# A change to a kernel

A Trainium2 kernel in raw Bass. Each change is traced through the code before it is run; then its result is given, and at the end why.

## The inputs

From the reference program:

~~~python
kernel_name = 'mk_pixart_seq_d4_seqx_r8_a600f9'
~~~

The reference program's inputs, by name, type and shape:

~~~text
x: float32 [8, 256, 128]
cond_1024: float32 [8, 128]
ctx_1024: float32 [8, 1601, 128]
L0_xcond_W_mod: float32 [128, 768]
L0_xcond_b_mod: float32 [768]
L0_xcond_W_qkv: float32 [128, 384]
L0_xcond_b_qkv: float32 [384]
L0_xcond_W_proj: float32 [128, 128]
L0_xcond_b_proj: float32 [128]
L0_xcond_W_qc: float32 [128, 128]
L0_xcond_b_qc: float32 [128]
L0_xcond_W_kvc: float32 [128, 256]
L0_xcond_b_kvc: float32 [256]
L0_xcond_W_cproj: float32 [128, 128]
L0_xcond_b_cproj: float32 [128]
L0_xcond_W_mlp1: float32 [128, 512]
L0_xcond_b_mlp1: float32 [512]
L0_xcond_W_mlp2: float32 [512, 128]
L0_xcond_b_mlp2: float32 [128]
L1_xcond_ln1_w: float32 [256, 128]
L1_xcond_ln1_b: float32 [256]
L1_xcond_ln2_w: float32 [256, 128]
L1_xcond_ln2_b: float32 [256]
L1_xcond_ln3_w: float32 [256, 128]
L1_xcond_ln3_b: float32 [256]
L1_xcond_qkv_w: float32 [384, 128]
L1_xcond_sa_out_w: float32 [128, 128]
L1_xcond_q_w: float32 [128, 128]
L1_xcond_k_w: float32 [128, 128]
L1_xcond_v_w: float32 [128, 128]
L1_xcond_ca_out_w: float32 [128, 128]
L1_xcond_ffn_w1: float32 [512, 128]
L1_xcond_ffn_b1: float32 [512]
L1_xcond_ffn_w2: float32 [128, 512]
L1_xcond_ffn_b2: float32 [128]
L2_xcond_w_ada: float32 [128, 1152]
L2_xcond_b_ada: float32 [1152]
L2_xcond_w_qkv: float32 [128, 384]
L2_xcond_b_qkv: float32 [384]
L2_xcond_w_so: float32 [128, 128]
L2_xcond_b_so: float32 [128]
L2_xcond_w_q: float32 [128, 128]
L2_xcond_b_q: float32 [128]
L2_xcond_w_kv: float32 [128, 256]
L2_xcond_b_kv: float32 [256]
L2_xcond_w_co: float32 [128, 128]
L2_xcond_b_co: float32 [128]
L2_xcond_w_m1: float32 [128, 1024]
L2_xcond_b_m1: float32 [1024]
L2_xcond_w_m2: float32 [512, 128]
L2_xcond_b_m2: float32 [128]
L3_xcond_ln_gamma: float32 [128]
L3_xcond_ln_beta: float32 [128]
L3_xcond_Wq: float32 [128, 128]
L3_xcond_Wk: float32 [128, 128]
L3_xcond_Wv: float32 [128, 128]
L3_xcond_router_W: float32 [384, 3]
L3_xcond_router_b: float32 [3]
L3_xcond_e_w1: float32 [3, 384, 256]
L3_xcond_e_b1: float32 [3, 256]
L3_xcond_e_w2: float32 [3, 256, 128]
L3_xcond_e_b2: float32 [3, 128]
L3_xcond_gate_w1: float32 [384, 128]
L3_xcond_gate_b1: float32 [128]
L3_xcond_gate_w2: float32 [128, 128]
L3_xcond_gate_b2: float32 [128]
L3_xcond_out_w: float32 [128, 128]
L3_xcond_out_b: float32 [128]
~~~

## The kernel

This version passes the check below. Parts that the changes do not touch are left out, as marked.

~~~python
from contextlib import ExitStack
import numpy as np
import concourse.bass as bass
from concourse import mybir
F32 = mybir.dt.float32
FP8 = mybir.dt.float8e4
BF16 = mybir.dt.bfloat16
ALU = mybir.AluOpType
ACT = mybir.ActivationFunctionType
AX = mybir.AxisListType
P = 128
B, T, D = 8, 256, 128
TOK = B * T
S = 1601
NH, HD = 16, 8
G = 4
NG = NH // G
CH = 512
NC = TOK // CH
PARTS = 3
PAIRS = ((0, 0), (0, 1), (0, 2), (1, 0), (1, 1), (2, 0))
RUNS = ((0, 3), (3, 5), (5, 6))
GROUPS = len(PAIRS)
STACK = GROUPS * HD
MASK_ROWS = 4
MAX_ROW = STACK + MASK_ROWS
ROWS = MAX_ROW + PARTS
NQ = 4
NU = B * NG
VW = 16
WIN, SHIFT, TOPK = 64, 32, 16
CT = (S + P - 1) // P
C_SIZES = [min(P, S - j * P) for j in range(CT)]
C_CHUNKS = [(0, 401), (401, 400), (801, 400), (1201, 400)]
Q_AHEAD = 2
BIG = 1e30
HEAD_SCALE = HD ** -0.5
L_WEIGHTS = [
# ... lines 39 to 46 left out
L_VECS = [
# ... lines 48 to 55 left out
EPS = [1e-6, 1e-5, 1e-6, 1e-5]
MOD_SELF = [(1, 0, 2), (0, 1, None), (1, 0, 2)]
MOD_CROSS = [(None, None, None), (2, 3, None), (4, 3, 5)]
MOD_MLP = [(4, 3, 5), (4, 5, None), (7, 6, 8)]
def offsets(blocks):
    out, at = {}, 0
    for name, n in blocks:
        out[name] = at
        at += n
    return out, at
W_OFF = [offsets(w) for w in L_WEIGHTS]
V_OFF = [offsets(v) for v in L_VECS]
W_MAX = max(n for _, n in W_OFF)
V_MAX = max(n for _, n in V_OFF)
C_ONES, C_MEAN, C_ID = 0, 1, 2
N_CONST = 3
STARTED = ["a3_" + n for n in ("kv_mm", "k_out", "v_out", "av", "s_free", "exp", "out", "mt")]
class Signal:
    def __init__(self, sem):
        self.sem, self.base = sem, 0
    def at(self, n):
        return self.base + n
    def passed(self, n):
        self.base += n
class Program:
    def __init__(self, nc, ctx, io):
# ... lines 82 to 97 left out
        dram = lambda name, shape, dt: nc.dram_tensor(name, shape, dt, kind="Internal").ap()
# ... lines 99 to 101 left out
        self.kc_dram = dram("kc_dram", (2, NH // 2, 2, STACK, S), BF16)
        self.o_dram = dram("o_dram", (2, NG, P, T), F32)
        self.r_dram = dram("r_dram", (2, NH, T), F32)
        self.ctxn_dram = dram("ctxn_dram", (B, P, S), F32)
    def sb(self, name, shape, dt=F32, ctx=None):
        self.n_names += 1
        return (ctx or self.ctx).enter_context(self.nc.sbuf_tensor(f"{name}_{self.n_names}", shape, dt))
    def ps(self, name, shape, ctx, dt=F32):
        self.n_names += 1
        return ctx.enter_context(self.nc.psum_tensor(f"{name}_{self.n_names}", shape, dt))
    def sig(self, name):
        if name not in self.signals:
            self.signals[name] = Signal(self.ctx.enter_context(self.nc.semaphore(name)))
        return self.signals[name]
def part_rows(rows, cols):
    return rows[:, :, :, cols].rearrange("h f (d j) c -> (h f d) j c", j=GROUPS)
def store_q(sp, rows, cols, parts, signal):
    dst = part_rows(rows, cols)
    for i, (j0, j1) in enumerate(RUNS):
        n = j1 - j0
        src = parts[:, i:i + 1, :]
        sp.dma_start(dst[:, j0:j1, :], src.to_broadcast([P, n, src.shape[2]]) if n > 1 else src).then_inc(signal.sem, 16)
def store_k(sp, rows, cols, parts, signal):
    dst = part_rows(rows, cols)
    for j0, j1 in RUNS:
        sp.dma_start(dst[:, j0:j1, :], parts[:, 0:j1 - j0, :]).then_inc(signal.sem, 16)
def weight(p, layer, name, n=0):
    return p.w[:, W_OFF[layer][0][name] + n, :]
def vector(p, layer, name, n=0):
    at = V_OFF[layer][0][name] + n
    return p.vec[:, at:at + 1]
def stage_load(p, layer):
    nc, (w_off, n_w), (v_off, n_v) = p.nc, W_OFF[layer], V_OFF[layer]
    loaded, act_ready, mm_ready, mod_ready, rows_set = (p.sig(s) for s in ("w_loaded", "cact_ready", "mod_mm", "mod_ready", "rows_set"))
    n_mod = dict(L_WEIGHTS[layer]).get("mod", 0)
    n_dma = 2 + (5 if layer == 0 else 0)
    scale_slots = [] if layer == 3 else [m[layer][0] for m in (MOD_SELF, MOD_CROSS, MOD_MLP) if m[layer][0] is not None]
# ... lines 139 to 143 left out
        def _(sp):
            sp.dma_start(p.w[:, 0:n_w, :], p.io[f"w{layer}"]).then_inc(loaded.sem, 16)
            sp.dma_start(p.vec[:, 0:n_v], p.io[f"v{layer}"]).then_inc(loaded.sem, 16)
            for s in started:
                sp.sem_inc(s.sem, 1)
            if layer == 0:
                sp.dma_start(p.cond[:], p.io["cond"]).then_inc(loaded.sem, 16)
                sp.dma_start(p.const[:], p.io["const"]).then_inc(loaded.sem, 16)
                sp.dma_start(p.neg_id[:], p.io["neg_id"]).then_inc(loaded.sem, 16)
                sp.dma_start(p.id_bf[:], p.io["id_bf"]).then_inc(loaded.sem, 16)
                sp.dma_start(p.x[:], p.io["x"]).then_inc(loaded.sem, 16)
            sp.wait_ge(loaded.sem, loaded.at(16 * n_dma))
        if layer == 0:
            @block.gpsimd
            def _(pool):
                for hf in range(2):
                    nc.gpsimd.memset(p.q_st[64 * hf + 32:64 * hf + 64], 0.0).then_inc(rows_set.sem, 1)
                pool.wait_ge(rows_set.sem, rows_set.at(2))
        if n_mod:
            @block.scalar
            def _(act):
                act.wait_ge(loaded.sem, loaded.at(16 * n_dma))
                nc.scalar.activation(p.cact[:], p.cond[:], ACT.Copy if layer == 1 else ACT.Silu).then_inc(act_ready.sem, 1)
            @block.tensor
            def _(pe):
                pe.wait_ge(loaded.sem, loaded.at(16 * n_dma))
                pe.wait_ge(act_ready.sem, act_ready.at(1))
                for s in range(n_mod):
                    last = nc.tensor.matmul(mod_ps[:, s, :], weight(p, layer, "mod", s), p.cact[:], start=True, stop=True)
                last.then_inc(mm_ready.sem, 1)
            @block.vector
            def _(dve):
                if layer == 0:
                    for hf in range(2):
                        nc.vector.memset(p.k_flat[64 * hf + 32:64 * hf + 64], -1.0)
                dve.wait_ge(mm_ready.sem, mm_ready.at(1))
                bias = p.vec[:, v_off["mod"]:v_off["mod"] + n_mod]
                nc.vector.tensor_tensor(p.modv[:, 0:n_mod, :], mod_ps[:, 0:n_mod, :],
                                        bias[:, :, None].to_broadcast([P, n_mod, B]), ALU.add).then_inc(mod_ready.sem, 1)
                dve.wait_ge(mod_ready.sem, mod_ready.at(1))
                for s in scale_slots:
                    last = nc.vector.tensor_scalar(p.modv[:, s, :], p.modv[:, s, :], 1.0, None, ALU.add)
                last.then_inc(mod_ready.sem, 1)
# ... lines 187 to 193 left out
def stage_context_norm(p):
    nc = p.nc
    NT, LAST = (S + P - 1) // P, S % P
    names = ("cn_loaded", "cn_stats", "cn_aggr", "cn_ve", "cn_rstd", "cn_norm", "cn_turned", "cn_out", "cn_stored")
    loaded, stats_r, aggr_r, ve_r, rstd_r, norm_r, turned, out_r, stored = (p.sig(s) for s in names)
    NB = (NT + 3) // 4
# ... lines 200 to 226 left out
        def _(pool):
            for k in range(2):
                nc.gpsimd.memset(raw[:, k, NT - 1, :], 0.0).then_inc(loaded.sem, 1)
            nc.gpsimd.memset(p.va[:], 1.0).then_inc(loaded.sem, 1)
            pool.wait_ge(loaded.sem, loaded.at(3))
# ... lines 232 to 255 left out
        def _(pe):
            for b in range(B):
                pe.wait_ge(norm_r.sem, norm_r.at(b + 1))
                for q in range(NB):
                    n = b * NB + q
                    if n >= 4:
                        pe.wait_ge(out_r.sem, out_r.at(n - 3))
                    for j in range(4 * q, min(4 * q + 4, NT)):
                        last = nc.tensor.transpose(turn_ps[:, n % 4, j % 4, :], raw[:, b % 2, j, :], p.const[:, C_ID, :])
                    last.then_inc(turned.sem, 1)
        @block.scalar
        def _(act):
            for b in range(B):
                act.wait_ge(ve_r.sem, ve_r.at(2 * b + 2))
                nc.scalar.activation(rstd[:, b % 2, :], rv[:, b % 2, :], ACT.Sqrt).then_inc(rstd_r.sem, 1)
                if b >= 2:
                    act.wait_ge(p.sig(f"cn_stored{b % 2}").sem, p.sig(f"cn_stored{b % 2}").at(16 * (b // 2)))
                for q in range(NB):
                    n = b * NB + q
                    w = min(4, NT - 4 * q) * P
                    act.wait_ge(turned.sem, turned.at(n + 1))
                    nc.scalar.activation(out[:, b % 2, 4 * q * P:4 * q * P + w],
                                         turn_ps[:, n % 4, :, :].rearrange("p j c -> p (j c)")[:, 0:w], ACT.Copy).then_inc(out_r.sem, 1)
# ... lines 279 to 350 left out
    def wait_h(self, eng, c):
        eng.wait_ge(self.s["h"].sem, self.s["h"].at(2 * c + 2))
    def done(self):
        for n, k in self.totals.items():
            self.s[n].passed(k)
def mod_slot(p, layer, slot):
    if slot is None:
        return lambda b: None
    return lambda b: p.modv[:, slot, b:b + 1]
class OutProj:
    def __init__(self, p, ctx, layer, w, v, gate, banks):
        self.p, self.layer, self.w, self.v, self.gate, self.banks = p, layer, w, v, gate, banks
        self.biased = layer != 1
        self.res = p.sb("op_res", [P, NC, CH], F32, ctx)
        self.bias = p.sb("op_bias", [P, 1], F32, ctx)
        self.mm, self.read, self.bo, self.x_ready = (p.sig("op_" + n) for n in ("mm", "read", "bo", "x"))
    def pe(self, pe):
        nc, p = self.p.nc, self.p
        if self.biased:
            nc.tensor.matmul(self.banks[:, 0, 0:1], weight(p, self.layer, self.w), vector(p, self.layer, self.v),
                             start=True, stop=True).then_inc(self.mm.sem, 1)
        for c in range(NC):
            if c >= 2:
                pe.wait_ge(self.read.sem, self.read.at(c - 1))
            nc.tensor.matmul(self.banks[:, (c + 1) % 3, :], weight(p, self.layer, self.w), p.o_all[:, c * CH:(c + 1) * CH],
                             start=True, stop=True).then_inc(self.mm.sem, 1)
# ... lines 377 to 398 left out
    def wait_banks(self, eng):
        eng.wait_ge(self.read.sem, self.read.at(NC + 1))
    def done(self):
        self.mm.passed(NC + (1 if self.biased else 0))
        self.read.passed(NC + 1)
        self.x_ready.passed(NC)
def stage_project(p, layer):
# ... lines 406 to 410 left out
    NI = NC * len(whats)
    stepn = 2 if rope else 1
    NV = TOK // P // 4
    proj, pf, chain, parts, stored, v_mm, v_out, v_st, ones_r, tab = (
        p.sig("pj_" + s) for s in ("mm", "pf", "chain", "parts", "stored", "vmm", "vout", "vst", "ones", "tab"))
    PER = 7 if rope else 4
# ... lines 417 to 481 left out
        def _(pool):
            nc.gpsimd.memset(va[:], 1.0).then_inc(ones_r.sem, 1)
# ... lines 484 to 518 left out
def split_dve(nc, dve, chain, done, value, parts, ready):
    nc.vector.tensor_copy(parts[0], value).then_inc(chain.sem, 1)
    dve.wait_ge(chain.sem, chain.at(done + 1))
    nc.vector.tensor_tensor(value, value, parts[0], ALU.subtract).then_inc(chain.sem, 1)
    dve.wait_ge(chain.sem, chain.at(done + 2))
    nc.vector.tensor_copy(parts[1], value).then_inc(chain.sem, 1)
    dve.wait_ge(chain.sem, chain.at(done + 3))
    nc.vector.tensor_tensor(parts[2], value, parts[1], ALU.subtract).then_inc(ready.sem, 1)
class Onward:
    FIRST = (0, 1, 2, 5)
    OP, MEAN, VAR, DIAG, NORM, PROJ = range(6)
# ... lines 530 to 541 left out
        self.per = 2 if self.rope else 1
        self.s = {n: p.sig("n_" + n) for n in ("mean", "xc", "sq", "var", "rv", "rstd", "diag", "bc", "xn", "h")}
        self.s.update({n: p.sig("on_" + n) for n in ("bmm", "pchain", "pparts", "st0", "st", "loaded")})
        self.s.update(bias=p.sig("op_bo"), op=p.sig("op_mm"), res=p.sig("op_read"), x=p.sig("op_x"), proj=p.sig("pj_mm"), f=p.sig("pj_pf"),
                      dchain=p.sig("pj_chain"), dparts=p.sig("pj_parts"))
# ... lines 547 to 550 left out
    def waves(self, first, upto):
        for w in range(first, upto):
            for c in range(NC):
                k = w - self.FIRST[c]
                if 0 <= k < 6:
                    yield k, c
    ALL = FIRST[-1] + 6
    def pe(self, pe, ready, exps, ocopy):
        nc, p, s = self.p.nc, self.p, self.s
        if self.biased:
            nc.tensor.matmul(self.bank[:, 3, 0:1], weight(p, self.layer, "so"), vector(p, self.layer, "v"), start=True, stop=True).then_inc(s["bmm"].sem, 1)
        for k, c in self.waves(0, self.ALL):
# ... lines 563 to 568 left out
            elif k == self.MEAN:
                if c == 0:
                    pe.wait_ge(exps.sem, exps.at(2 * NU * 2))
                if c == 3:
                    pe.wait_ge(ocopy.sem, ocopy.at(NU))
                pe.wait_ge(s["x"].sem, s["x"].at(c + 1))
                nc.tensor.matmul(self.stat[:, c, :], p.const[:, C_MEAN, :], p.x[:, cols], start=True, stop=True).then_inc(s["mean"].sem, 1)
# ... lines 576 to 640 left out
    def dve_begin(self, dve):
        nc, p, s = self.p.nc, self.p, self.s
        if self.biased:
            dve.wait_ge(s["bmm"].sem, s["bmm"].at(1))
            nc.vector.tensor_tensor(self.bias[:], self.bank[:, 3, 0:1], vector(p, self.layer, "so"), ALU.add).then_inc(s["bias"].sem, 1)
        else:
            nc.vector.memset(self.bias[:], 0.0).then_inc(s["bias"].sem, 1)
        dve.wait_ge(s["bias"].sem, s["bias"].at(1))
        self.n_split = 0
# ... lines 650 to 682 left out
    def pool(self, pool, table):
        done = 0
        for c in (1, 2):
            done = self.split(pool, self.p.nc.gpsimd, self.s["pchain"], done, c, self.s["pparts"], table)
    def sp(self, sp, x_done, stores):
        p, s = self.p, self.s
        k_st = p.k_flat[:].rearrange("p (t h c) -> p t h c", t=NG, h=2)
        sp.wait_ge(x_done.sem, x_done.at(2 * NU * 2))
        for st in stores:
            sp.wait_ge(st.sem, st.at(96))
# ... lines 693 to 706 left out
    def done(self):
        for n, k in self.totals.items():
            self.s[n].passed(k)
class Plan:
    def __init__(self, cross, NT, NCH, KU, VU, lead, turn):
        self.cross, self.NT, self.NS, self.KU = cross, NT, 2 * G * NCH, KU
        self.last = NU * NT
        self.ring, self.items = [], {}
        self.at, self.nth, self.n_act, self.n_dve = {}, {}, 0, 0
        sent = 0
        for k in range(-1, self.last):
            mine = self.items[k] = []
            for b in range(1, B) if cross else [0]:
                mine += [("k", b, i) for i in range(KU) if k == self.k_step(b, i)]
                mine += [("v", b, i) for i in range(VU) if k == self.v_step(b, i)]
            upto = min(NU * self.NS, ((k + 1) * self.NS // NT + lead) // 2 * 2)
            while sent < upto:
                n, i = divmod(sent, self.NS)
                mine.append(("s", n, i))
                sent += 1
                if sent >= self.NS + turn and (sent - turn) % self.NS == 0:
                    mine.append(("m", (sent - turn) // self.NS - 1))
                if sent == NU * self.NS:
                    first = (sent - turn) // self.NS
                    mine += [("m", n) for n in range(first, NU)]
        for k in range(-1, self.last):
            for item in self.items[k]:
                self.at[item] = len(self.ring)
                self.ring.append(item)
    def k_step(self, b, i):
        if not self.cross:
            return (4 if self.KU == 8 else 8) * (i + 1)
        start = max(2, (b - 1) * NG * self.NT - 16)
        return start + 4 * i if self.KU == 4 else start + 6 * (i // 2) + 2 * (i % 2)
    def v_step(self, b, i):
        if not self.cross:
            return 36 + 4 * i
        return max(self.k_step(b, self.KU - 1) + 2, (b - 1) * NG * self.NT + 6) + 2 * i
    def count(self, on_act):
        for item in self.ring:
            if item[0] in on_act:
                self.nth[item] = self.n_act = self.n_act + 1
            else:
                self.nth[item] = self.n_dve = self.n_dve + 1
    def step_of(self, item):
        return next(k for k, items in self.items.items() if item in items)
def by_step(pairs):
    out = {}
    for it, what in pairs:
        out.setdefault(it, []).append(what)
    return out
def stage_attention(p, layer, kind):
    nc = p.nc
    cross = kind == "cross"
    topk = cross and layer == 2
    masked = layer == 2 and not cross
    rope = layer == 1
    biased = layer != 1
    NKEY = S if cross else T
    NT = (NKEY + P - 1) // P
    sizes = [min(P, NKEY - j * P) for j in range(NT)]
    chunks = C_CHUNKS if cross else [(0, T)]
    NCH = len(chunks)
    HQ = 2 * G
    KSTEP = 2 if rope else 1
    KU, VU = 4 * KSTEP, 4
    B0 = 1 if cross else 0
    ahead = range(1, B) if cross else [0]
    q_index = lambda b: b // NQ + (1 if not cross or b % NQ >= Q_AHEAD else 0)
    BANKS, XBANKS = 4, 3
    NPROB = 4 if topk else 5
    TAIL = 24
    if topk:
        lead, turn = HQ * NCH + 16, 8
    elif cross:
        lead, turn = HQ * NCH + 24, 10
    else:
        lead, turn = 32, 8
    plan = Plan(cross, NT, NCH, KU, VU, lead, turn)
    plan.count("kvms" if topk else "kvm")
    NS, END = plan.NS, plan.last
    ring, items = plan.ring, plan.items
    ctx_src = p.ctxn_dram if layer == 0 else p.io["ctxT"]
    g = {s: p.sig("at_" + s) for s in (
        ["init", "ring", "rout", "mx", "red", "m", "x", "exp", "av", "ocopy", "chain", "ctx", "tab", "kcp", "kp0", "kp1", "kst0", "kst1",
         "recip", "rs0", "rs1", "out", "zero", "t16"]
        + [f"{s}{i}" for s in ("k", "q", "v", "mrow", "ost") for i in range(4)] + [f"{s}{i}" for s in ("nl", "rl") for i in range(2)])}
    chain_at = by_step((plan.step_of(("s", n, NS - 1)), n) for n in range(NU))
    turned_at = by_step((plan.step_of(("m", n)), n) for n in range(NU))
    av_step = lambda s: s + (3 if s % NT == 0 and s else 2)
    values_at = by_step((av_step(s), s) for s in range(plan.last))
    unit_end = [av_step(n * NT + NT - 1) for n in range(NU)]
    ocopy_at = by_step((unit_end[n], n) for n in range(NU))
    ostore_at = by_step((unit_end[n] + 2, n) for n in range(NU))
    last_av = [unit_end[NG * b + NG - 1] for b in range(B)]
    nload_at = by_step((last_av[b] + 6, b) for b in range(B))
    recip_at = by_step((last_av[b] + 10, b) for b in range(B))
    rstore_at = by_step((last_av[b] + 10, b) for b in range(B))
    rload_at = by_step((last_av[b] + 14, b) for b in range(B))
    norm_at = by_step((last_av[b] + 16, b) for b in range(B))
    split_at = by_step((plan.step_of(("k", b, KSTEP * c + KSTEP - 1)), (b, c)) for b in ahead for c in range(4))
    kstore_at = by_step((k + 6, bc) for k, items in split_at.items() for bc in items)
    kload_at = by_step((max((n - NG + 1) * NT + 3, plan.k_step(n // NG, KU - 1) + 8), n) for n in range(NG, NU)) if cross else {}
    ctx_at = by_step((plan.v_step(b - 1, VU - 1) + 2, b) for b in range(2, B)) if cross else {}
    bload_at = by_step((-1 if b < 2 else (b - 2) * NG * NT, b) for b in range(Q_AHEAD if cross else 0, B))
    with ExitStack() as ctx:
        NKB = 4
        NVB = 2 if cross else 4
        q_st = p.sb("q_masked", [P, NQ, NH // 2, T], BF16, ctx) if masked else p.q_st
        k_st = p.k_flat[:, 0:2 * NG * S].rearrange("p (t h c) -> p t h c", t=NG, h=2) if cross else \
            p.k_flat[:, 0:NKB * 2 * NG * T].rearrange("p (t h c) -> p t h c", t=NKB * NG, h=2)
        slot_of = (lambda n: n % NG) if cross else (lambda n: n % (NKB * NG))
        va = p.va if cross else p.sb("va_self", [P, NVB, NT, NH, VW], F32, ctx)
        prob = p.sb("prob", [P, NPROB, G * T], F32, ctx)
        o_sb = p.sb("o_sb", [P, NG, T], F32, ctx)
        num = p.sb("num", [P, 2, T], F32, ctx)
        den = p.sb("den", [P, 2, T // HD], F32, ctx)
        rden = p.sb("rden", [P, 2, T], F32, ctx)
        mpart = p.sb("mpart", [P, 4, HQ, 8 if topk else NCH], F32, ctx)
        mtmp = p.sb("mtmp", [P, HQ], F32, ctx)
        mx = p.sb("mx", [P, 4, HQ], F32, ctx)
        mp = p.sb("mp", [P, 4, 2, PARTS, G], BF16, ctx)
        mT = p.sb("mT", [2 * PARTS * G, 4, P], BF16, ctx)
        zero = p.sb("zero", [1, 512], BF16, ctx)
        ctx_t = p.sb("ctx_t", [P, S], F32, ctx)
        kf = p.sb("kf", [P, 2, KSTEP, 401], F32, ctx)
        k3 = p.sb("k3", [P, 2, PARTS, 401], BF16, ctx)
        table = None
        if rope:
            table = p.sb("table", [P, 2, S], F32, ctx)
        if topk:
            s_sb = p.sb("s_sb", [P, 4, S], F32, ctx)
            un = p.sb("un", [P, 2, HQ, S], FP8, ctx)
            m8b = p.sb("m8b", [P, 2, 8], F32, ctx)
        ring_ps = p.ps("ring", [P, BANKS, 512], ctx)
# ... lines 842 to 845 left out
        def place(i):
            rest, hf = divmod(i, 2)
            rest, c = divmod(rest, NCH)
            pl, qt = divmod(rest, 2)
            return pl, hf, qt, c, hf * G + pl * 2 + qt
        def tile_nth(n, i):
            rest, hf = divmod(i, 2)
            return n * HQ + rest // NCH * 2 + hf
        def split_k(eng, ops, chain, done, b, c):
# ... lines 855 to 879 left out
        def _(sp):
# ... lines 881 to 884 left out
                        sp.dma_start(q_st[rows, par], p.io["qmask"][:, None, :].to_broadcast([MASK_ROWS, NH // 2, T])).then_inc(g["init"].sem, 16)
                    sp.dma_start(k_st[rows].rearrange("r t h c -> r (t h) c"), p.io["kmask"][:, None, :].to_broadcast([MASK_ROWS, NKB * NH // 2, T])).then_inc(g["init"].sem, 16)
            def load_q(b):
                if b >= NQ:
                    sp.wait_ge(g["x"].sem, g["x"].at(2 * (b - NQ + 1) * NG * NT))
                for hf in range(2):
                    sp.dma_start(q_st[64 * hf:64 * hf + STACK, b % NQ], p.q_dram[:, hf, :, b * T:(b + 1) * T].rearrange("h r c -> r h c")).then_inc(g[f"q{b % NQ}"].sem, 16)
            def load_k_self(b):
                if b >= NKB:
                    sp.wait_ge(g["x"].sem, g["x"].at(2 * (b - NKB + 1) * NG * NT))
                for hf in range(2):
                    dst = k_st[64 * hf:64 * hf + STACK, NG * (b % NKB):NG * (b % NKB) + NG].rearrange("r t h c -> r (t h) c")
                    sp.dma_start(dst, p.k_dram[:, hf, :, b * T:(b + 1) * T].rearrange("h r c -> r h c")).then_inc(g[f"k{b % NKB}"].sem, 16)
            def load_v(b):
                if b >= NVB:
                    sp.wait_ge(g["av"].sem, g["av"].at((b - NVB + 1) * NG * NT))
                sp.dma_start(va[:, b % NVB].rearrange("p j h w -> p j (h w)"), p.v_dram[b]).then_inc(g[f"v{b % NVB}"].sem, 16)
            def load_ctx(b):
                if b >= 2:
                    sp.wait_ge(g["ring"].sem, g["ring"].at(plan.at["v", b - 1, VU - 1] + 1))
                sp.dma_start(ctx_t[:], ctx_src[b]).then_inc(g["ctx"].sem, 16)
            def store_keys(b, c):
                c0, w = C_CHUNKS[c]
                sp.wait_ge(g[f"kp{c % 2}"].sem, g[f"kp{c % 2}"].at(2 * (b - B0) + c // 2 + 1))
                store_k(sp, p.kc_dram[b % 2], slice(c0, c0 + w), k3[:, c % 2, :, 0:w], g[f"kst{c % 2}"])
            def load_k(n):
                b, t = divmod(n, NG)
                sp.wait_ge(g["x"].sem, g["x"].at(2 * (n - NG + 1) * NT))
                for k in range(2):
                    sp.wait_ge(g[f"kst{k}"].sem, g[f"kst{k}"].at(96 * b))
                for hf in range(2):
                    src = p.kc_dram[b % 2, 2 * t:2 * t + 2, hf].rearrange("h r c -> r h c")
                    sp.dma_start(k_st[64 * hf:64 * hf + STACK, t], src).then_inc(g[f"k{t}"].sem, 16)
            def max_rows(n):
                b, t = divmod(n, NG)
                sp.wait_ge(g["rout"].sem, g["rout"].at(plan.nth["m", n]))
                for hf in range(2):
                    sp.dma_start(q_st[64 * hf + MAX_ROW:64 * hf + ROWS, b % NQ, 2 * t:2 * t + 2, :], mT[12 * hf:12 * hf + 12, n % 4]).then_inc(g[f"mrow{n % 4}"].sem, 16)
            def store_o(n):
                b, t = divmod(n, NG)
                sp.wait_ge(g["ocopy"].sem, g["ocopy"].at(n + 1))
                sp.dma_start(p.o_dram[b % 2, t], o_sb[:, t]).then_inc(g[f"ost{t}"].sem, 16)
            def load_o(b):
                for t in range(NG):
                    sp.wait_ge(g[f"ost{t}"].sem, g[f"ost{t}"].at(16 * (b + 1)))
                if b >= 2:
                    sp.wait_ge(g["out"].sem, g["out"].at(b - 1))
                sums = p.o_dram[b % 2].rearrange("t (k r) c -> (t k) r c", k=G)
                sp.dma_start(num[:, b % 2], sums[:, 0:HD, :]).then_inc(g[f"nl{b % 2}"].sem, 16)
                sp.dma_start(den[:, b % 2], sums[:, HD, :]).then_inc(g[f"nl{b % 2}"].sem, 16)
            def store_r(b):
                sp.wait_ge(g["recip"].sem, g["recip"].at(b + 1))
                sp.dma_start(p.r_dram[b % 2], den[:, b % 2]).then_inc(g[f"rs{b % 2}"].sem, 16)
            def load_r(b):
                sp.wait_ge(g[f"rs{b % 2}"].sem, g[f"rs{b % 2}"].at(16 * (b // 2 + 1)))
                sp.dma_start(rden[:, b % 2], p.r_dram[b % 2][:, None, :].to_broadcast([NH, HD, T])).then_inc(g[f"rl{b % 2}"].sem, 16)
            for b in bload_at.get(-1, []):
                load_q(b)
                load_k_self(b)
                load_v(b)
            load_ctx(B0)
            if rope:
                sp.dma_start(table[:], p.io["rope"]).then_inc(g["tab"].sem, 16)
            for k in range(-1, END + TAIL):
                for n in turned_at.get(k, []):
                    max_rows(n)
                if k >= 0:
                    for b in bload_at.get(k, []):
                        load_q(b)
                        if not cross:
                            load_k_self(b)
                            load_v(b)
                    for b, c in kstore_at.get(k, []):
                        store_keys(b, c)
                    for n in kload_at.get(k, []):
                        load_k(n)
                    for b in ctx_at.get(k, []):
                        load_ctx(b)
                for n in ostore_at.get(k, []):
                    store_o(n)
                for b in nload_at.get(k, []):
                    load_o(b)
                for b in rstore_at.get(k, []):
                    store_r(b)
                for b in rload_at.get(k, []):
                    load_r(b)
            if onward:
                onward.sp(sp, g["x"], [g["kst0"], g["kst1"]])
        @block.tensor
        def _(pe):
            pe.wait_ge(g["zero"].sem, g["zero"].at(1))
            nc.tensor.matmul(av_ps[:].rearrange("p u c -> p (u c)"), zero[:, 0:P], zero[:], start=True, stop=True)
            if masked:
                pe.wait_ge(g["init"].sem, g["init"].at(32 * (NQ + 1)))
            def ring_free(r):
                if r >= BANKS:
                    old = ring[r - BANKS]
                    s = g["red" if old[0] == "s" and not topk else "rout"]
                    pe.wait_ge(s.sem, s.at(plan.nth[old]))
            def score(r, n, i):
                b, t = divmod(n, NG)
                pl, hf, qt, c, _ = place(i)
                c0, w = chunks[c]
                if i == 0:
                    if cross and b >= 1:
                        pe.wait_ge(g[f"k{t}"].sem, g[f"k{t}"].at(32 * b))
                    elif t == 0 and not cross:
                        pe.wait_ge(g[f"k{b % NKB}"].sem, g[f"k{b % NKB}"].at(32 * (b // NKB + 1)))
                    if t == 0 and q_index(b):
                        pe.wait_ge(g[f"q{b % NQ}"].sem, g[f"q{b % NQ}"].at(32 * q_index(b)))
                rows = slice(64 * hf, 64 * hf + MAX_ROW)
                ring_free(r)
                nc.tensor.matmul(ring_ps[:, r % BANKS, 0:w], q_st[rows, b % NQ, 2 * t + pl, qt * P:(qt + 1) * P], k_st[rows, slot_of(n), pl, c0:c0 + w],
                                 start=True, stop=True).then_inc(g["ring"].sem, 1)
            def turn_max(r, n):
                pe.wait_ge(g["m"].sem, g["m"].at(n + 1))
                ring_free(r)
                nc.tensor.transpose(ring_ps[0:2 * PARTS * G, r % BANKS, :].bitcast(BF16)[:, 0:P], mp[:, n % 4].rearrange("p f i k -> p (f i k)"), p.id_bf[:]).then_inc(g["ring"].sem, 1)
            def k_proj(r, b, i):
                c, turn = divmod(i, KSTEP)
                c0, w = C_CHUNKS[c]
                if i == 0:
                    pe.wait_ge(g["ctx"].sem, g["ctx"].at(16 * (b - B0 + 1)))
                ring_free(r)
                nc.tensor.matmul(ring_ps[:, r % BANKS, 0:w], weight(p, layer, "ckr" if turn else "ck"), ctx_t[:, c0:c0 + w], start=True, stop=True).then_inc(g["ring"].sem, 1)
            def v_proj(r, i):
                ring_free(r)
                for j in range(4 * i, min(4 * i + 4, CT)):
                    last = nc.tensor.matmul(ring_ps[0:C_SIZES[j], r % BANKS, (j % 4) * P:(j % 4 + 1) * P], ctx_t[:, j * P:j * P + C_SIZES[j]], weight(p, layer, "cv"), start=True, stop=True)
                last.then_inc(g["ring"].sem, 1)
            def ring_item(item):
                r = plan.at[item]
                if item[0] == "s":
                    score(r, *item[1:])
                elif item[0] == "m":
                    turn_max(r, item[1])
                elif item[0] == "k":
                    k_proj(r, *item[1:])
                else:
                    v_proj(r, item[2])
            def x_scores(s):
                n, j = divmod(s, NT)
                b, t = divmod(n, NG)
                keys = slice(j * P, j * P + sizes[j])
                if j == 0:
# ... lines 1030 to 1046 left out
            def values(s):
                n, j = divmod(s, NT)
                b, t = divmod(n, NG)
                pe.wait_ge(g["exp"].sem, g["exp"].at(2 * s + 2))
                if j == 0:
                    if n >= 1:
                        pe.wait_ge(g["ocopy"].sem, g["ocopy"].at(n))
                    if t == 0 and cross and b >= 1:
                        pe.wait_ge(g["rout"].sem, g["rout"].at(plan.nth["v", b, VU - 1]))
                    elif t == 0 and not cross:
                        pe.wait_ge(g[f"v{b % NVB}"].sem, g[f"v{b % NVB}"].at(16 * (b // NVB + 1)))
                for pl in range(2):
# ... lines 1059 to 1066 left out
            for k in range(END + 4):
                mine = items.get(k, [])
                if k < END:
                    x_scores(k)
                for item in mine[:2]:
                    ring_item(item)
                for s in values_at.get(k, []):
                    values(s)
                for item in mine[2:]:
                    ring_item(item)
            if onward:
                pe.wait_ge(g["rout"].sem, g["rout"].at(plan.n_act))
                pe.wait_ge(g["red"].sem, g["red"].at(plan.n_dve))
                onward.pe(pe, g["out"], g["exp"], g["ocopy"])
        @block.scalar
        def _(act):
            def k_out(r, b, i):
                c, turn = divmod(i, KSTEP)
                w = C_CHUNKS[c][1]
                before = 2 * (b - B0) + c // 2
                act.wait_ge(g["ring"].sem, g["ring"].at(r + 1))
                if turn == 0 and before > 0:
                    act.wait_ge(g[f"kp{c % 2}"].sem, g[f"kp{c % 2}"].at(before))
                src = ring_ps[:, r % BANKS, 0:w]
# ... lines 1091 to 1095 left out
            def v_out(r, b, i):
                k = min(4, CT - 4 * i)
                act.wait_ge(g["ring"].sem, g["ring"].at(r + 1))
                if b >= 2:
                    act.wait_ge(g["av"].sem, g["av"].at((b - 1) * NG * NT))
                rows = C_SIZES[4 * i + k - 1]
                nc.scalar.activation(p.va[0:rows, b % 2, 4 * i:4 * i + k, :, 0:HD], ring_ps[0:rows, r % BANKS, 0:k * P].rearrange("p (k h d) -> p k h d", k=k, d=HD),
                                     ACT.Copy).then_inc(g["rout"].sem, 1)
            def max_out(r, n):
                act.wait_ge(g["ring"].sem, g["ring"].at(r + 1))
                if n >= 4:
                    act.wait_ge(g[f"mrow{n % 4}"].sem, g[f"mrow{n % 4}"].at(32 * (n // 4)))
                nc.scalar.activation(mT[:, n % 4], ring_ps[0:2 * PARTS * G, r % BANKS, :].bitcast(BF16)[:, 0:P], ACT.Copy).then_inc(g["rout"].sem, 1)
            def mark(q):
                n, i = divmod(q, HQ)
                pl, qt = divmod(i // 2, 2)
                act.wait_ge(g["chain"].sem, g["chain"].at(q // 2 * 8 + 7 + q % 2))
                if i < 2 and n >= 2:
                    act.wait_ge(g["x"].sem, g["x"].at(2 * (n - 1) * NT))
                nc.scalar.activation(un[:, n % 2, q % 2 * G + pl * 2 + qt, :], s_sb[:, q % 4, :], ACT.Relu, scale=1.0 / BIG, bias=1.0, saturate=False).then_inc(g["t16"].sem, 1)
            def score_out(r, n, i):
                q = tile_nth(n, i)
                c0, w = chunks[place(i)[3]]
                if c0 == 0 and q >= 4:
                    mark(q - 4)
                    act.wait_ge(g["t16"].sem, g["t16"].at(q - 3))
                act.wait_ge(g["ring"].sem, g["ring"].at(r + 1))
                nc.scalar.activation(s_sb[:, q % 4, c0:c0 + w], ring_ps[:, r % BANKS, 0:w], ACT.Copy).then_inc(g["rout"].sem, 1)
            def ring_out(item):
                r = plan.at[item]
                if item[0] == "k":
                    k_out(r, *item[1:])
                elif item[0] == "v":
                    v_out(r, *item[1:])
                elif item[0] == "m":
                    max_out(r, item[1])
                elif topk:
                    score_out(r, *item[1:])
            def expo(s, hf):
                size = sizes[s % NT]
                act.wait_ge(g["x"].sem, g["x"].at(2 * s + hf + 1))
                if hf == 0 and s >= NPROB:
                    act.wait_ge(g["av"].sem, g["av"].at(s - NPROB + 1))
                nc.scalar.activation(prob[0:size, s % NPROB, hf * 512:(hf + 1) * 512], x_ps[0:size, (2 * s + hf) % XBANKS, :], ACT.Exp, scale=HEAD_SCALE).then_inc(g["exp"].sem, 1)
            def sums_out(n):
                act.wait_ge(g["av"].sem, g["av"].at((n + 1) * NT))
                if n >= NG:
                    act.wait_ge(g[f"ost{n % NG}"].sem, g[f"ost{n % NG}"].at(16 * (n // NG)))
                nc.scalar.activation(o_sb[:, n % NG, :], av_ps[:, n % 2, :], ACT.Copy).then_inc(g["ocopy"].sem, 1)
            for item in items[-1]:
                ring_out(item)
            for k in range(END + TAIL):
                if topk and k == (NU - 1) * NT - 1:
                    for q in range(NU * HQ - 4, NU * HQ):
                        mark(q)
                if k < END:
                    expo(k, 0)
                    expo(k, 1)
                for n in ocopy_at.get(k, []):
                    sums_out(n)
                for item in items.get(k, []):
                    ring_out(item)
            if onward:
                onward.act(act)
        @block.gpsimd
        def _(pool):
            mchain = p.sig("at_mchain")
            KPER = 6 if rope else 3
            done = {"m": 0, "k": 0}
            def chain(n):
                top = mpart[:, n % 4, :, 0]
                if topk:
                    pool.wait_ge(g["chain"].sem, g["chain"].at((n + 1) * HQ // 2 * 8 - 6))
                elif cross:
                    pool.wait_ge(g["mx"].sem, g["mx"].at(n + 1))
                    top = mx[:, n % 4]
                else:
                    pool.wait_ge(g["red"].sem, g["red"].at((n + 1) * NS))
                if n >= 4:
                    pool.wait_ge(g["ring"].sem, g["ring"].at(plan.at["m", n - 4] + 1))
                m = done["m"]
                top = top.rearrange("p (f k) -> p f k", f=2)
                rest = mtmp[:].rearrange("p (f k) -> p f k", f=2)
                nc.gpsimd.tensor_copy(mp[:, n % 4, :, 0, :], top).then_inc(mchain.sem, 1)
                pool.wait_ge(mchain.sem, mchain.at(m + 1))
                nc.gpsimd.tensor_tensor(rest, top, mp[:, n % 4, :, 0, :], ALU.subtract).then_inc(mchain.sem, 1)
                pool.wait_ge(mchain.sem, mchain.at(m + 2))
                nc.gpsimd.tensor_copy(mp[:, n % 4, :, 1, :], rest).then_inc(mchain.sem, 1)
# ... lines 1184 to 1187 left out
            def normalise(b):
                pool.wait_ge(g[f"nl{b % 2}"].sem, g[f"nl{b % 2}"].at(32 * (b // 2 + 1)))
                pool.wait_ge(g[f"rl{b % 2}"].sem, g[f"rl{b % 2}"].at(16 * (b // 2 + 1)))
                nc.gpsimd.tensor_tensor(p.o_all[:, b * T:(b + 1) * T], num[:, b % 2], rden[:, b % 2], ALU.mult).then_inc(g["out"].sem, 1)
            for k in range(-1, END + TAIL):
                for n in chain_at.get(k, []) if k >= 0 else []:
                    chain(n)
                for b, c in split_at.get(k, []):
                    done["k"] = split_k(pool, nc.gpsimd, g["kcp"], done["k"], b, c)
                for n in chain_at.get(k, []) if k < 0 else []:
                    chain(n)
                for b in norm_at.get(k, []):
                    normalise(b)
            if onward:
# ... lines 1202 to 1205 left out
        def _(dve):
            nc.vector.memset(zero[:], 0.0).then_inc(g["zero"].sem, 1)
            def unit_max(n):
                dve.wait_ge(g["red"].sem, g["red"].at((n + 1) * NS))
                nc.vector.tensor_reduce(mx[:, n % 4], mpart[:, n % 4], AX.X, ALU.max).then_inc(g["mx"].sem, 1)
            def reduce(n, i):
                pl, hf, qt, c, row = place(i)
                r = plan.at["s", n, i]
                if i == 0 and n >= 4:
                    dve.wait_ge(g["m"].sem, g["m"].at(n - 3))
                dve.wait_ge(g["ring"].sem, g["ring"].at(r + 1))
                nc.vector.tensor_reduce(mpart[:, n % 4, row, c:c + 1], ring_ps[:, r % BANKS, 0:chunks[c][1]], AX.X, ALU.max).then_inc(g["red"].sem, 1)
                if cross and (i == 1 and n > 0):
                    unit_max(n - 1)
                if cross and (n, i) == (NU - 1, NS - 1):
                    unit_max(n)
            def top16(n, i):
                q = tile_nth(n, i) - 1
                base = q // 2 * 8
                row = place(i)[4] - G
                if q % HQ == 0 and n >= 4:
                    dve.wait_ge(g["m"].sem, g["m"].at(n - 3))
                for k in range(2):
# ... lines 1229 to 1241 left out
            def recip(b):
                dve.wait_ge(g[f"nl{b % 2}"].sem, g[f"nl{b % 2}"].at(32 * (b // 2 + 1)))
                nc.vector.reciprocal(den[:, b % 2], den[:, b % 2]).then_inc(g["recip"].sem, 1)
            for k in range(-1, END + TAIL):
                for item in items.get(k, []):
                    if item[0] == "s" and not topk:
                        reduce(*item[1:])
                    elif item[0] == "s" and item[2] % (2 * NCH) == 2 * NCH - 1:
                        top16(*item[1:])
                if onward and k == END + 2:
                    onward.dve_begin(dve)
                    onward.dve(dve, 0, 2, table)
                for b in recip_at.get(k, []):
                    recip(b)
                if onward and k == END + 6:
                    onward.dve(dve, 2, 3, table)
            if onward:
                if rope:
                    dve.wait_ge(g["tab"].sem, g["tab"].at(16))
                onward.dve(dve, 3, onward.ALL, table)
    totals = {"ring": len(ring), "rout": plan.n_act, "red": plan.n_dve, "m": NU, "x": 2 * plan.last, "exp": 2 * plan.last, "av": plan.last, "ocopy": NU,
              "recip": B, "out": B, "zero": 1, "rs0": 16 * B // 2, "rs1": 16 * B // 2}
    for i in range(4):
        totals[f"mrow{i}"] = 32 * NU // 4
        totals[f"ost{i}"] = 16 * B
        totals[f"q{i}"] = 32 * q_index(B - NQ + i)
        totals[f"k{i}"] = 32 * (B - 1) if cross else 32 * B // NKB
        if not cross:
            totals[f"v{i}"] = 16 * B // 4
    for i in range(2):
        totals[f"nl{i}"], totals[f"rl{i}"] = 32 * B // 2, 16 * B // 2
        totals[f"kp{i}"], totals[f"kst{i}"] = 2 * len(ahead), 96 * len(ahead)
    totals.update(ctx=16 * len(ahead))
    if cross:
        totals.update(mx=0 if topk else NU)
    elif masked:
        totals.update(init=32 * (NQ + 1))
    if rope:
        totals.update(tab=16)
    if topk:
        totals.update(t16=NU * HQ, chain=4 * NU * HQ)
    for k, v in totals.items():
        g[k].passed(v)
    if onward:
        onward.done()
def stage_mlp(p, layer):
# ... lines 1288 to 1291 left out
    NF = 4
    PERC = 2 * NF if glu else NF
# ... lines 1294 to 1307 left out
            def down(c):
                pe.wait_ge((h_glu if glu else h_act).sem, (h_glu if glu else h_act).at((c + 1) * NF))
                if c >= 1:
                    pe.wait_ge(y_res.sem, y_res.at(c))
                for f in range(NF):
                    last = nc.tensor.matmul(pp[:, 2, :], weight(p, layer, "m2", f), hid[:, c % 2, f, :], start=f == 0, stop=f == NF - 1)
                last.then_inc(y_mm.sem, 1)
# ... lines 1315 to 1329 left out
        def _(act):
            norm.act(act)
            for c in range(NC):
                for f in range(NF):
                    n = c * PERC + (2 * f if glu else f)
                    act.wait_ge(h_mm.sem, h_mm.at(n + 1))
                    if c >= 2:
                        act.wait_ge(y_mm.sem, y_mm.at(c - 1))
                    nc.scalar.activation(hid[:, c % 2, f, :], pp[:, n % 2, :], func, bias=vector(p, layer, "m1", f)).then_inc(h_act.sem, 1)
# ... lines 1339 to 1382 left out
        def _(pe):
            norm.pe(pe)
            for c in range(NC):
                norm.wait_h(pe, c)
                if c >= 3:
                    pe.wait_ge(out.sem, out.at(c - 2))
                nc.tensor.matmul(pp[:, c % 3, :], weight(p, 3, "cq"), norm.h[:, c, :], start=True, stop=True).then_inc(mm.sem, 1)
        @block.scalar
        def _(act):
            norm.act(act)
            for c in range(NC):
                act.wait_ge(mm.sem, mm.at(c + 1))
                nc.scalar.activation(q[:, c * CH:(c + 1) * CH], pp[:, c % 3, :], ACT.Copy).then_inc(out.sem, 1)
        @block.vector
        def _(dve):
            norm.dve(dve)
            for c in range(NC):
                norm.wait_h(dve, c)
                nc.vector.tensor_copy(nx[:, c * CH:(c + 1) * CH], norm.h[:, c, :]).then_inc(cp.sem, 1)
# ... lines 1402 to 1405 left out
def stage_attention3(p, q):
    nc = p.nc
    NT = (S + P - 1) // P
    sizes = [min(P, S - j * P) for j in range(NT)]
    chunks = [(0, 401), (401, 400), (801, 400), (1201, 400)]
    NV = (NT + 3) // 4
    g = {n: p.sig("a3_" + n) for n in ("ctx", "kv_mm", "k_out", "v_out", "qc", "s", "s_free", "chain", "m", "mt", "nm", "x", "exp", "av", "rden", "out")}
    with ExitStack() as ctx:
# ... lines 1414 to 1431 left out
        def load(sp, b, par):
            sp.dma_start(ctx_t[:, par], p.io["ctxT"][bass.ds(b, 1)].rearrange("b p s -> (b p) s")).then_inc(g["ctx"].sem, 16)
        @block.sync
        def _(sp):
            def next_context(b, par):
                sp.wait_ge(g["kv_mm"].sem, g["kv_mm"].at(b * (4 + NV)))
                sp.wait_ge(g["ctx"].sem, g["ctx"].at(16 * (b + 1)))
                load(sp, b + 1, 1 - par)
            load(sp, 0, 0)
            with sp.Fori(0, B // 2 - 1) as it:
                for half in range(2):
                    next_context(2 * it + half, half)
            next_context(B - 2, 0)
        @block.tensor
        def _(pe):
            pe.wait_ge(g["chain"].sem, g["chain"].at(1))
            with pe.Fori(0, B // 2) as it:
                for half in range(2):
# ... lines 1450 to 1471 left out
                    for i in range(8):
                        qt, c = divmod(i, 4)
                        c0, w = chunks[c]
                        pe.wait_ge(g["s_free"].sem, g["s_free"].at(b * 8 + max(i - 1, 0)))
# ... lines 1476 to 1483 left out
                    def scores(j):
                        pe.wait_ge(g["exp"].sem, g["exp"].at(b * NT + max(j - 1, 0)))
                        out = x_ps[0:sizes[j], j % 2, 0:T]
                        nc.tensor.matmul(out, kt[:, j * P:j * P + sizes[j]], q_b[:], start=True, stop=False)
                        nc.tensor.matmul(out, ones[:, 0:sizes[j]], negm[:], start=False, stop=True).then_inc(g["x"].sem, 1)
# ... lines 1489 to 1512 left out
        def _(dve):
            nc.vector.memset(ones[:], 1.0).then_inc(g["chain"].sem, 1)
            with dve.Fori(0, B // 2) as it:
                for half in range(2):
# ... lines 1517 to 1524 left out
                    for i in range(8):
                        qt, c = divmod(i, 4)
                        dve.wait_ge(g["s"].sem, g["s"].at(b * 8 + i + 1))
                        nc.vector.tensor_reduce(mpart[:, qt, c:c + 1], s_ps[:, i % 2, 0:chunks[c][1]], AX.X, ALU.max).then_inc(g["s_free"].sem, 1)
# ... lines 1529 to 1549 left out
def stage_experts(p, nx):
    nc = p.nc
    E, RB, BANKS = 3, 2, 7
# ... lines 1553 to 1556 left out
    NUSE = len(uses)
    at = {(k, i): n for n, (k, i, _) in enumerate(uses)}
    reads = {"act": [n for n, u in enumerate(uses) if u[2] == "act"], "dve": [n for n, u in enumerate(uses) if u[2] == "dve"]}
    g = {n: p.sig("ex_" + n) for n in ("mm", "act", "dve", "an_mm", "an", "ch", "rw", "lg", "ex", "w", "y", "routed", "res", "x", "out")}
    def nth(eng, c, n):
        return c * len(reads[eng]) + reads[eng].index(n) + 1
    with ExitStack() as ctx:
# ... lines 1564 to 1573 left out
        ring = p.ps("ex_ring", [P, BANKS, CH], ctx)
# ... lines 1575 to 1577 left out
        def _(pe):
# ... lines 1579 to 1588 left out
            for c in range(NC):
                cols = slice(c * CH, (c + 1) * CH)
                for n, (kind, i, _) in enumerate(uses):
                    before = c * NUSE + n - BANKS
                    if before >= 0:
                        pc, pn = divmod(before, NUSE)
                        eng = uses[pn][2]
                        pe.wait_ge(g[eng].sem, g[eng].at(nth(eng, pc, pn)))
# ... lines 1597 to 1617 left out
        def _(act):
            act.wait_ge(g["an"].sem, g["an"].at(1))
            for c in range(NC):
                for n, (kind, i, eng) in enumerate(uses):
# ... lines 1622 to 1647 left out
                    ins.then_inc(g["act"].sem, 1)
                    if kind == "r" and i == E - 1:
                        act.wait_ge(g["lg"].sem, g["lg"].at(c + 1))
                        nc.scalar.activation(lg[:, c % 2].rearrange("p e c -> p (e c)"), lg[:, c % 2].rearrange("p e c -> p (e c)"), ACT.Exp).then_inc(g["ex"].sem, 1)
        @block.vector
        def _(dve):
# ... lines 1654 to 1659 left out
            def step(ins):
                ins.then_inc(g["ch"].sem, 1)
                dve.wait_ge(g["ch"].sem, g["ch"].at(ch + 1))
                return ch + 1
            for c in range(NC):
# ... lines 1665 to 1674 left out
                for e in range(E):
                    n = c * NUSE + at["y", e]
                    dve.wait_ge(g["mm"].sem, g["mm"].at(n + 1))
                    if c >= 1 and e == 0:
                        dve.wait_ge(g["mm"].sem, g["mm"].at((c - 1) * NUSE + at["o", 0] + 1))
                    nc.vector.scalar_tensor_tensor(y[:, e, :], ring[:, n % BANKS, :], vector(p, 3, "eb2", e), e3[e], ALU.add, ALU.mult).then_inc(g["dve"].sem, 1)
# ... lines 1681 to 1694 left out
        def _(sp):
            for c in range(NC):
                sp.wait_ge(g["x"].sem, g["x"].at(c + 1))
                sp.dma_start(p.io["out"][:, c * CH:(c + 1) * CH], p.x[:, c * CH:(c + 1) * CH]).then_inc(g["out"].sem, 16)
            sp.wait_ge(g["out"].sem, g["out"].at(16 * NC))
# ... lines 1700 to 1733 left out
def turned(w):
    return np.ascontiguousarray(w.reshape(w.shape[0], NH, 2, HD // 2)[:, :, ::-1, :]).reshape(w.shape)
def blocks(w):
    k, n = w.shape[0] // P, w.shape[1] // P
    return w.reshape(k, P, n, P).transpose(1, 0, 2, 3).reshape(P, k * n, P)
def columns(v):
    return v.reshape(-1, P).T
def layout(i):
    def g(layer, name):
        return np.asarray(i[f"L{layer}_xcond_{name}"])
# ... lines 1744 to 1770 left out
def kernel(**inputs):
# ... lines 1772 to 1775 left out
    for name, a in {**layout(inputs), **constants()}.items():
        a = np.ascontiguousarray(a)
        arrays[f"in_{name}"] = a
        io[name] = nc.dram_tensor(f"in_{name}", a.shape, mybir.dt.from_np(a.dtype), kind="ExternalInput").ap()
    io["out"] = nc.dram_tensor("out_0", (D, TOK), F32, kind="ExternalOutput").ap()
# ... lines 1781 to 1784 left out
~~~

## The check

Each version is built for the chip and then run in the instruction-level simulator with its race detector on. The run must end, and the outputs must be finite and agree with the reference within bounds. A version can fail by a data race, a semaphore race, a deadlock, NaN or inf, wrong values, a read of memory that it has not written, or a refusal by the build. The simulator fills memory that was never written with NaN and refuses most reads of bytes that still belong to an earlier tile.

## Change 1, to the kernel above

~~~diff
--- before.py
+++ after.py
@@ -797,7 +797,6 @@
     values_at = by_step((av_step(s), s) for s in range(plan.last))
     unit_end = [av_step(n * NT + NT - 1) for n in range(NU)]
     ocopy_at = by_step((unit_end[n], n) for n in range(NU))
-    ostore_at = by_step((unit_end[n] + 2, n) for n in range(NU))
     last_av = [unit_end[NG * b + NG - 1] for b in range(B)]
     nload_at = by_step((last_av[b] + 6, b) for b in range(B))
     recip_at = by_step((last_av[b] + 10, b) for b in range(B))
@@ -920,10 +919,6 @@
                 sp.wait_ge(g["rout"].sem, g["rout"].at(plan.nth["m", n]))
                 for hf in range(2):
                     sp.dma_start(q_st[64 * hf + MAX_ROW:64 * hf + ROWS, b % NQ, 2 * t:2 * t + 2, :], mT[12 * hf:12 * hf + 12, n % 4]).then_inc(g[f"mrow{n % 4}"].sem, 16)
-            def store_o(n):
-                b, t = divmod(n, NG)
-                sp.wait_ge(g["ocopy"].sem, g["ocopy"].at(n + 1))
-                sp.dma_start(p.o_dram[b % 2, t], o_sb[:, t]).then_inc(g[f"ost{t}"].sem, 16)
             def load_o(b):
                 for t in range(NG):
                     sp.wait_ge(g[f"ost{t}"].sem, g[f"ost{t}"].at(16 * (b + 1)))
@@ -960,8 +955,6 @@
                         load_k(n)
                     for b in ctx_at.get(k, []):
                         load_ctx(b)
-                for n in ostore_at.get(k, []):
-                    store_o(n)
                 for b in nload_at.get(k, []):
                     load_o(b)
                 for b in rstore_at.get(k, []):
@@ -1142,6 +1135,8 @@
                 if n >= NG:
                     act.wait_ge(g[f"ost{n % NG}"].sem, g[f"ost{n % NG}"].at(16 * (n // NG)))
                 nc.scalar.activation(o_sb[:, n % NG, :], av_ps[:, n % 2, :], ACT.Copy).then_inc(g["ocopy"].sem, 1)
+                act.wait_ge(g["ocopy"].sem, g["ocopy"].at(n + 1))
+                nc.scalar.dma_start(p.o_dram[n // NG % 2, n % NG], o_sb[:, n % NG]).then_inc(g[f"ost{n % NG}"].sem, 16)
             for item in items[-1]:
                 ring_out(item)
             for k in range(END + TAIL):
~~~

### Trace

1. Hunks in order.
 - Hunk 1 drops the table `ostore_at` (step `unit_end[n] + 2`).
 - Hunk 2 drops `store_o` on SP: its wait on `ocopy` and the DMA from `o_sb[:, t]` to `o_dram[b % 2, t]`, incrementing `ost{t}` by 16.
 - Hunk 3 drops its call, which ran in SP order among `load_o`, `store_r` and the rest.
 - Hunk 4 makes `sums_out(n)` on ScalarE wait `ocopy >= n + 1`, then issue the same DMA itself at step `unit_end[n]`.

2. Operands and names. `n // NG % 2` is `b % 2` and `n % NG` is `t`, so source, destination and semaphore match the removed line. A plain fp32 DMA from SBUF to DRAM may be issued from the ACT queue.

3. Is `o_sb` complete when the DMA is issued? The activation carries `.then_inc(g["ocopy"].sem, 1)`, and the wait for `n + 1` precedes the DMA. Units are copied in order, so the count n + 1 means this copy finished. PE's and the tail's waits on `ocopy` are unchanged.

4. Can ScalarE stall for ever? The new wait depends only on its previous instruction. For n >= NG, `ost{n % NG}` must reach 16 * (n // NG), which the preceding store of that slot supplies from the same queue. This also protects `o_sb` from overwriting. `load_o(b)` needs 16 * (b + 1). One increment per slot and batch gives 16 * B at the end, as in `totals`. A second store on one `ost` starts only after the first has reached its full count, so partial counts do not mix.

5. What did SP's order protect besides this? `o_dram` has two halves: batch b rewrites the half that `load_o(b - 2)` reads by two DMAs, signalling `nl{b % 2}`. Completion of that read is seen by `recip` on DVE and `normalise` on Pool. In the passing code, SP's `store_r(b - 2)` waited on `recip` first and the later `store_o` followed in program order. The question is whether ScalarE has another chain.

6. Self attention by hand: T = 256, NT = 2, NG = 4, so a batch takes 8 steps and NS = 8. For b = 0, the last tile is s = 7, `av_step` gives 9, hence `last_av[0]` = 9. `load_o(0)` is at SP step 15, `recip(0)` at DVE step 19, `store_r(0)` at SP step 19, `normalise(0)` at Pool step 25. For n = 8 (batch 2, t = 0), s = 17 gives `unit_end[8]` = 19. The old store sat at SP step 21, after `store_r(0)`. The new store sits at ScalarE step 19.

7. Does ScalarE step 19 inherit `recip(0)` through DVE, PE and `av`? `sums_out(8)` waits `av >= 18`, produced by `values(17)` at PE step 19. Of the ring items of step 19 PE runs only `mine[:2]` before it, each waiting for a ring item four earlier. Steps send at least four scores here, so those are from step 18 or earlier. DVE performs its items of step 19 before `recip(0)`, hence every `red` needed is incremented ahead of the `nl0` wait. No edge arises there.

8. Does a maximum row carry the order? The `m` item of unit 9 is sent when 88 scores are out, (k + 1) * 4 + 32 >= 88, so k = 13; SP stores that row before `load_o(0)` at 15. Even a later row DMA would prove only that the load was issued: the Trainium skill's DMA page says two DMAs are not ordered by their queue and only the completion semaphore gives order. The `ost0 >= 32` wait covers batch 1's store to the other half. Pool waits on `nl0` only at step 25. `x_scores` is partly left out, but runs on PE; no printed `nl` wait lies anywhere before this store.

9. Does cross attention share this? NT = 13 makes a batch 52 steps. `recip(b - 2)` lies about 11 steps into batch b - 1, while the scores of batch b's first unit are sent roughly 23 steps before that batch. Their reductions follow `recip` on DVE and feed PE, `av` and ScalarE, so the half is free there. The non-top-k case closes this way.

10. Weighing. The uncovered pair is `load_o(0)` reading `o_dram[0]` and the `sums_out(8)` DMA writing `o_dram[0, 0]` in self attention, recurring for later batches. Four steps usually separate them in time, so values may survive, but no semaphore orders them. The forecast is a DRAM data race report.

Verdict before the run: it fails with a data race (chance of passing: 12 in 100).

### Result

The version failed with a data race.

~~~text
RaceCondition: Single-core race (core 0)
WRITE(o_dram) without proper synchronization with prior op READ(o_dram) that updates at_nl0 to 16, but this WRITE only waited on at_nl0 >= 0. Both are SDMA packets (numbered per (queue, engine) ring, over the whole run, in the order their producers registered them): prior is packets on HWDGE queue of SP (qSPDynamicHW) engines 0,1,2,3,4,5,6,7,8,9,10,11,12,13,14,15 (#109 on engine 0); current is packets on HWDGE queue of Activation (qActDynamicHW) engines 0,1,2,3,4,5,6,7,8,9,10,11,12,13,14,15 (#8 on engine 0): different DMA queues, and nothing but a waited semaphore orders packets across queues. [cut]
Prior Instruction I-1188 :  SP DMACopy wait:S[at_ost3]>=16 out=[dt.float32@num_36_set:[[512, 128], [1, 1], [1, 256]]] in=[dt.float32@o_dram_set:[[8192, 16], [256, 8], [1, 256]]] queue=qSPDynamicHW mode=Copy oob_is_err=True cce_op=AluOpType.bypass single_packet=False ant_dge_precooked=False  update:S[at_nl0]+=16
Current Instruction I-3010 : ACT DMACopy wait:S[at_ocopy]>=9 out=[dt.float32@o_dram_set:[[256, 128], [1, 256]]] in=[dt.float32@o_sb_35_set:[[1024, 128], [1, 256]]] queue=qActDynamicHW mode=Copy oob_is_err=True cce_op=AluOpType.bypass single_packet=False ant_dge_precooked=True  update:S[at_ost0]+=16
~~~

## Trying a fix

Steps 5, 6 and 10 found this fault: prior I-1188 is `load_o(0)` signalling `at_nl0`; current I-3010 is the `sums_out(8)` store, which waited on `at_ocopy>=9` but only `at_nl0 >= 0`. ScalarE must wait until both loads of batch b - 2 land, `nl{b % 2}` at 32 * (b // 2).

~~~diff
--- before.py
+++ after.py
@@ -1137,4 +1137,6 @@
                 nc.scalar.activation(o_sb[:, n % NG, :], av_ps[:, n % 2, :], ACT.Copy).then_inc(g["ocopy"].sem, 1)
                 act.wait_ge(g["ocopy"].sem, g["ocopy"].at(n + 1))
+                if n >= 2 * NG:
+                    act.wait_ge(g[f"nl{n // NG % 2}"].sem, g[f"nl{n // NG % 2}"].at(32 * (n // NG // 2)))
                 nc.scalar.dma_start(p.o_dram[n // NG % 2, n % NG], o_sb[:, n % NG]).then_inc(g[f"ost{n % NG}"].sem, 16)
             for item in items[-1]:
~~~

Unit 8 now waits for `nl0` at 32, the full count of both reads by `load_o(0)`. The next `nl0` increments need stores issued after this wait, so they cannot fill its count. The new risk is a deadlock, but SP issues the load at step 15 from stores of batch 0, while ScalarE waits at step 19; the cross gap is wider. Left-out lines leave a small risk. Chance of passing: 92 in 100.

The patched version passed the check.

The run confirms that the added wait on both reads of batch b - 2 clears the report, without a deadlock, in every layer simulated; the patched version was not run on a chip. It cures the fault. At units with `n % NG` not 0 the wait is already met and adds no order. ScalarE, with its later copies and exponentials, may stand until the loads land. No other printed place shows the same slip.

## Why change 1 failed

The rule is in the message, "nothing but a waited semaphore orders packets across queues", and the Trainium skill's DMA page agrees that across queues only the full completion count gives order. Before the change, SP had run `store_r(b - 2)`, whose wait on `recip` implied that both loads had landed, before it issued `store_o` for batch b. A run on the chip could give wrong values too: the late read could return batch 2's sums. How often is not run.

The trace in hindsight. The outcome was reached by the real cause. Steps 5 and 6 decided it, and their recounts hold: `unit_end[8]` = 17 + 2 = 19, `last_av[0]` = 7 + 2 = 9, the load at 15, `recip(0)` at 19.

Step 7's "only `mine[:2]`" leaves out `x_scores(19)`, which the printed PE loop runs first in that step, and `values(16)`. The message settles the doubt of steps 7 and 8 whether PE, `av` or a row DMA carries the order: the write "only waited on at_nl0 >= 0". Step 8 leaned on `x_scores`, which is partly left out. Its sentence that a later row DMA "would prove only that the load was issued" says too little: within one ring a later packet's write comes after an earlier packet's read, so a waited row DMA would also order the load's reads on the rings that it shares. It would still not cover the whole load, which runs on all 16 engines, while a row DMA from 12 partitions cannot use all of them.

Step 10's recurrence for later batches and its guess that values may survive were not run by themselves. Step 9 leaves the top-k case open. The patched version has the wait there too, so its pass does not show whether that case needs it.

To carry over. When a DMA store moves to another engine's queue, list the waits that earlier instructions on the old queue had already made. For a reused DRAM half, check that the new queue waits, directly or through another engine's semaphore, for the full completion count of the last load from it.
